# A change to a kernel

A Trainium2 kernel in raw Bass. Each change is traced through the code before it is run; then its result is given, and at the end why.

## The inputs

From the reference program:

~~~python
kernel_name = 'mk_recurrent_d1_jaxref_r8_50cd53'
~~~

The reference program's inputs, by name, type and shape:

~~~text
L0_attn_hidden_states: float32 [8, 512, 128]
L0_attn_Wq: float32 [256, 128]
L0_attn_bq: float32 [256]
L0_attn_Wk: float32 [256, 128]
L0_attn_bk: float32 [256]
L0_attn_Wv: float32 [256, 128]
L0_attn_bv: float32 [256]
L0_attn_Wo: float32 [128, 256]
L0_attn_bo: float32 [128]
L0_ffn_wq: float32 [128, 128]
L0_ffn_wk: float32 [128, 128]
L0_ffn_wv: float32 [128, 128]
L0_ffn_wp: float32 [128, 128]
L0_ffn_wo: float32 [128, 128]
L0_ffn_ln1_g: float32 [128]
L0_ffn_ln1_b: float32 [128]
L0_ffn_ln2_g: float32 [128]
L0_ffn_ln2_b: float32 [128]
L0_ffn_sel_w: float32 [128, 32]
L0_ffn_keys: float32 [32, 128, 128]
L0_ffn_values: float32 [32, 128, 128]
~~~

## The kernel

This version passes the check below. Parts that the changes do not touch are left out, as marked.

~~~python
from contextlib import ExitStack
import concourse.bass as bass
from concourse import mybir
F32 = mybir.dt.float32
FR = mybir.dt.float32r
U32 = mybir.dt.uint32
ALU = mybir.AluOpType
ACT = mybir.ActivationFunctionType
X = mybir.AxisListType.X
P = 128
B, S = 8, 512
T = S // P
H, HD = 16, 8
E, TOPK = 32, 4
NF = 59
RF = 2 * NF
RQ = RF + HD
RK = RQ + 1
QH = 4
NQ = H // QH
CE = S // P
NC = E // CE
USLOTS = 3
PSLOTS = 8
# ... lines 25 to 34 left out
STATS1, MEAN1, NORM1, STATS2, MEAN2, NORM2, XN, Z, Y, VM, MG0, QK, MG1, V, MG2 = range(15)
# ... lines 36 to 61 left out
    at = f[:, None] * np.arange(S)[None, :]
# ... lines 63 to 74 left out
def build(nc, x, Wq, bq, Wk, bk, Wv, bv, Wo, bo, wq, wk, wv, wp, wo, ln1_g, ln1_b, ln2_g, ln2_b,
          sel_w, keys, values, c_span, c_cos, c_sin, c_key, c_ident, c_pick, c_iota, out):
    spill = nc.dram_tensor("spill", (4, P, S), F32, kind="Internal").ap()
    spill_w = nc.dram_tensor("spill_w", (2, P, 2 * RF), F32, kind="Internal").ap()
    low_keys = nc.dram_tensor("low_keys", (P, NC, S), F32, kind="Internal").ap()
    low_vals = nc.dram_tensor("low_vals", (P, NC, S), F32, kind="Internal").ap()
    spill_row = nc.dram_tensor("spill_row", (NQ, QH * T, P), F32, kind="Internal").ap()
    spill_main = nc.dram_tensor("spill_main", (T, P), F32, kind="Internal").ap()
    with ExitStack() as ctx:
# ... lines 84 to 93 left out
        key_table = xres[0:RF, :, :].rearrange("p t d -> p (t d)")
        halves = [(rot_a, rot_b)[n // 4][:, n // 2 % 2, (n % 2) * 2 * P:(n % 2 + 1) * 2 * P] for n in range(6)]
        WqA, WkA, WvA, WoT = (v.rearrange("p (c n) -> p c n", c=2) for v in halves[0:4])
        WoA, span = halves[4], halves[5][:, 0:2 * RF]
        wpF, bo_row = rot_b[:, 1, 0:P], rot_b[:, 1, P:2 * P]
        prob = sb("prob", [P, PSLOTS, S])
        biasA = sb("biasA", [P, 3, 2])
        wqk = sb("wqk", [P, P])
        wvo = sb("wvo", [P, P + 1])
        y_bias = sb("y_bias", [P, 1])
        bqbk = sb("bqbk", [P, 1])
        out_bias = sb("out_bias", [P, P])
# ... lines 106 to 108 left out
        keys_hi = sb("keys_hi", [P, E, P], FR)
        vals_hi = sb("vals_hi", [P, E, P], FR)
        cosT = sb("cosT", [RF, S])
        sinT = sb("sinT", [RF, S])
        pick = sb("pick", [2 * E, E], FR)
        iota = sb("iota", [P, TOPK, E])
        turn_w = sb("turn_w", [P, NQ, 2 * RF], FR)
# ... lines 116 to 120 left out
        carrier = sb("carrier", [P, 1])
# ... lines 122 to 132 left out
        u_hi = sb("u_hi", [P, USLOTS, QH, S], FR)
        u_lo = sb("u_lo", [P, USLOTS, QH, S], FR)
        w_hi, w_lo = u_lo[:, 0, 0, 0:2 * RF], u_lo[:, 0, 1, 0:2 * RF]
        def keys_lo(e):
            return u_lo[:, 1, e // CE % QH, e % CE * P:(e % CE + 1) * P]
        def vals_lo(e):
            return u_lo[:, 2, e // CE % QH, e % CE * P:(e % CE + 1) * P]
        vals_low_stage = u_hi[:, 0:2, :, :].rearrange("p u g i -> p (u g) i")
        keys_low_stage = u_lo[:, 1:3, :, :].rearrange("p u g i -> p (u g) i")
        q_hi, q_lo, k_hi, k_lo = (prob[:, 3 + n, :].bitcast(FR) for n in range(4))
        k_hi4 = sb("k_hi4", [P, USLOTS, QH, S], FR)
        k_lo4 = sb("k_lo4", [P, USLOTS, QH, S], FR)
# ... lines 145 to 148 left out
        mainrow = u_hi[0:1, USLOTS - 1, 0, :]
        ones_row = sb("ones_row", [1, P], FR)
        smain = sb("smain", [P, T, P])
        rmain = sb("rmain", [P, T])
        oT = sb("oT", [P, S])
        rhead = sb("rhead", [P, T, QH])
# ... lines 155 to 166 left out
        pick32 = gate[0:2 * E, 0, :]
        gateT = sb("gateT", [2 * E, S], FR)
        hid = prob[:, 0:3, :]
# ... lines 170 to 172 left out
        moeT = oT
        ps_turn = ps("ps_turn", [P, 2, S])
        ps_guard = ps("ps_guard", [P, 2, S])
        ps_score = ps("ps_score", [P, 2, S])
        ps_acc = ps("ps_acc", [P, 2, S])
        acc, mis = ps_acc[:, 0, :], ps_acc[:, 1, :]
        names = ("w_in x_in setup_pe setup_dve w_spilled w_turned dve_order xn_ready z_ready xnT_ps zT_ps xnT_ready "
# ... lines 180 to 186 stand in the diff
        s_kq = [s[f"kq{i}"] for i in range(NQ)]
        per = dict(x_in=16, xn_ready=1, z_ready=1, xnT_ps=1, zT_ps=1, xnT_ready=1, xfT_ready=1,
                   proj_ps=6, proj_hi=2, proj_done=3, y_ready=1, qk_spilled=64, q_turned=16 * 12, kq=64,
                   turn_ps=2 * H, rot_done=2 * H, u_sum=H, u_hi_done=H, u_lo_done=H, guard_ps=NT, max_done=NT,
                   maxT_ps=NQ, maxT_done=NQ, row_in=16 * NQ, row_out=16 * NQ, mainrow_out=16, score_ps=NT + T, exp_done=NT + T, pv_done=NQ * T + T,
                   oT_done=NQ, oTT_ps=NQ, attn_done=NQ, mg_ps=T, mmax_done=T + 1, mmaxT_ps=1, mmaxT_done=1,
                   mainrow_in=16, main_done=1, attnT_ps=1, attnT_ready=1, wo_ps=1, src2_ready=1, z2T_ps=1,
                   x2T_ready=1, x2_hi_done=1, x2_lo_done=1, hid_hi_done=E, hid_lo_done=E, lo_in=16, logit_ps=1, logit_ready=1, esel_done=1, gate_ready=1, gateT_ps=1, gateT_hi=1, gateT_done=1,
                   hid_ps=E, relu_done=E, gsel_ps=E, hg_done=E, moe_done=E, moeT_ready=1, moeTT_ps=1,
                   final_ready=1, fvar_ready=2, fvar_eps=2, frstd_ready=2, bvar_ready=1, bvar_eps=1, brstd_ready=1, vm_done=2, silu_in=1, esig_done=1, batch_done=1, stored=16, x_free=1, inverted=T, scaled=1, multiplied=1, xn_kept=1)
        FLINK, NLINK = 3 + (MAIN_OUT < CUT), 18
        NW = 28 * 16
# ... lines 199 to 203 left out
        mg_bank = (ps_guard[:, 0, :], ps_guard[:, 1, :], ps_turn[:, 1, :], ps_turn[:, 0, :])
# ... lines 205 to 209 left out
        def _(eng):
            def load(dst, src):
                eng.dma_start(dst, src).then_inc(s["w_in"], 16)
# ... lines 213 to 220 left out
            load(bo_row, bo.partition_broadcast(P))
# ... lines 222 to 229 left out
            load(key_table, c_key)
            load(pick32, c_pick)
            load(iota[:, :, :], c_iota.rearrange("p (k e) -> p k e", k=TOPK))
            eng.dma_start(prob[:, :, :].rearrange("p c (e h) -> p (c e) h", h=P), keys.rearrange("e d h -> d e h"))\
                .then_inc(s["keys_in"], 16)
            eng.wait_ge(s["setup_dve"], 6)
            eng.dma_start(spill_w[0], w_hi.bitcast(F32)).then_inc(s["w_spilled"], 16)
            eng.dma_start(spill_w[1], w_lo.bitcast(F32)).then_inc(s["w_spilled"], 16)
# ... lines 238 to 243 left out
            def low_weights(b):
                for c in range(QH, NC):
                    for done, dst, src, name in (("hid_ps", 1, low_keys, "keys_lo_in"),
                                                 ("moe_done", 2, low_vals, "vals_lo_in")):
                        eng.wait_ge(s[done], b * per[done] + CE * (c - QH + 1))
                        eng.dma_start(u_lo[:, dst, c % QH, :].bitcast(F32), src[:, c, :])\
                            .then_inc(s[f"{name}{c}"], 16)
            def quad_rows(q, parts):
                for dst, part in parts:
                    src = spill[part].rearrange("(q g d) i -> q d g i", g=QH, d=HD)[q]
                    eng.dma_start(dst[RF:RQ, q % USLOTS, :, :].bitcast(F32), src).then_inc(s_kq[q], 16)
            def guard_row(b, q):
# ... lines 256 to 260 left out
                eng.dma_start(u_hi[RQ:RK, q % USLOTS, :, :].bitcast(F32),
                              spill_row[q].rearrange("(o g t) i -> o g (t i)", o=1, g=QH)).then_inc(s["row_in"], 16)
            def front(b, beside):
                def wait(name, k):
                    eng.wait_ge(s[name], b * per[name] + k)
                wait("proj_done", 2)
                for n, src in enumerate((q_hi, q_lo, k_hi, k_lo)):
                    eng.dma_start(spill[n], src.bitcast(F32)).then_inc(s["qk_spilled"], 16)
                wait("qk_spilled", 64)
                for g in range(QH):
                    for r, part in enumerate((0, 1, 0)):
                        src = spill[part].rearrange("(q g d) i -> g d q i", g=QH, d=HD)[g]
                        eng.dma_start(turn_q[32 * g + HD * r:32 * g + HD * (r + 1), :, :].bitcast(F32), src)\
                           .then_inc(s["q_turned"], 16)
                quad_rows(0, ((u_hi, 0), (u_lo, 1), (k_hi4, 2), (k_lo4, 3)))
                for q in range(1, USLOTS):
                    quad_rows(q, ((k_hi4, 2), (k_lo4, 3)))
                if beside:
                    low_weights(b - 1)
                wait("mmaxT_done", 1)
                eng.dma_start(spill_main, mainrowT[:, :].bitcast(F32)).then_inc(s["mainrow_out"], 16)
                if beside:
                    eng.wait_ge(s["moe_done"], b * per["moe_done"])
                wait("mainrow_out", 16)
                eng.dma_start(mainrow.bitcast(F32), spill_main.rearrange("(o t) i -> o (t i)", o=1))\
                    .then_inc(s["mainrow_in"], 16)
                for q in range(1, USLOTS):
                    quad_rows(q, ((u_hi, 0), (u_lo, 1)))
                guard_row(b, 0)
            def early(b):
# ... lines 291 to 294 left out
                quad_rows(NQ - 1, ((u_hi, 0), (u_lo, 1), (k_hi4, 2), (k_lo4, 3)))
# ... lines 296 to 299 left out
            def batch(b, more):
# ... lines 301 to 309 left out
                if more:
                    front(b + 1, True)
# ... lines 312 to 314 left out
                wait("batch_done", 2)
                eng.dma_start(out[b].rearrange("(t p) d -> p t d", p=P), res[:, :, :]).then_inc(s["stored"], 16)
            def load_x(b):
                eng.dma_start(xin[:, :, :], x[b].rearrange("(t p) d -> p t d", p=P)).then_inc(s["x_in"], 16)
            for c in range(0, NC, 2):
                eng.wait_ge(s["weights_lo"], c + 2)
                eng.dma_start(prob[:, c:c + 2, :].rearrange("p c (e h) -> p (c e) h", h=P),
# ... lines 322 to 328 stand in the diff
            early(0)
            with eng.Fori(0, B - 1) as b:
                batch(b, True)
            batch(B - 1, False)
            eng.wait_ge(s["stored"], 16 * (B + 1))
        @block.tensor
        def _(eng):
            mm, tr = eng.matmul, eng.transpose
            eng.wait_ge(s["w_in"], NW)
            for c in range(2):
                tr(ps_turn[:, 0, c * P:(c + 1) * P], WoA[:, c * P:(c + 1) * P], ident[:, :])
            tail = mm(ps_turn[:, 1, 0:2 * RF], wpF, span, start=True, stop=True)
            tail.then_inc(s["setup_pe"], 1)
            eng.wait_ge(s["setup_dve"], 1)
            for c in range(2):
                mm(ps_score[:, 0, 0:P], WqA[:, c, :], WkA[:, c, :], start=c == 0, stop=c == 1)
            for c in range(2):
                mm(ps_score[:, 1, 0:P], WvA[:, c, :], WoT[:, c, :], start=c == 0, stop=c == 1)
            for c in range(2):
                mm(ps_guard[:, 0, 0:1], WkA[:, c, :], biasA[:, 0, c:c + 1], start=c == 0, stop=c == 1)
            for c in range(2):
                mm(ps_guard[:, 1, 0:1], WqA[:, c, :], biasA[:, 1, c:c + 1], start=c == 0, stop=c == 1)
            for c in range(2):
                mm(mis[:, 0:1], biasA[:, 0, c:c + 1].to_broadcast([P, P]), biasA[:, 1, c:c + 1],
                   start=c == 0, stop=c == 1)
            for c in range(2):
                tail = mm(acc[:, 0:P], biasA[:, 2, c:c + 1].to_broadcast([P, P]), WoT[:, c, :],
                          start=c == 0, stop=c == 1)
            tail.then_inc(s["setup_pe"], 1)
            eng.wait_ge(s["setup_dve"], 12)
            eng.wait_ge(s["w_turned"], 12 * 16)
            def front(b, at):
                def wait(name, k):
                    eng.wait_ge(s[name], b * per[name] + k)
                if at == XN:
                    wait("xn_ready", 1)
                    for t in range(T):
                        tail = tr(ps_turn[:, 0, t * P:(t + 1) * P], xn[:, t, :], ident[:, :])
                    tail.then_inc(s["xnT_ps"], 1)
                if at == Z:
                    wait("z_ready", 1)
                    for t in range(T):
                        tail = tr(ps_turn[:, 1, t * P:(t + 1) * P], zn[:, t, :], ident[:, :])
                    tail.then_inc(s["zT_ps"], 1)
                if at == Y:
                    wait("xnT_ready", 1)
                    mm(ps_turn[:, 0, :], wqk[:, :], xnT[:, :], start=True, stop=True).then_inc(s["proj_ps"], 1)
                    wait("xfT_ready", 1)
                    values_main(b, 0)
                if at == VM:
                    wait("y_ready", 1)
                    values_main(b, 1)
                if at == QK:
                    wait("vm_done", 2)
                    mm(ps_turn[:, 0, :], wqF[:, :], xfT[:, :], start=True, stop=True).then_inc(s["proj_ps"], 1)
                    mm(ps_turn[:, 1, :], wkF[:, :], xfT[:, :], start=True, stop=True).then_inc(s["proj_ps"], 1)
                if at == V:
                    wait("proj_done", 1)
                    for t in range(T):
                        tail = mm(ps_turn[:, 0, t * P:(t + 1) * P], xfT[:, t * P:(t + 1) * P], wvF[:, :],
                                  start=t == 0, stop=t == T - 1, skip_group_check=True)
                    tail.then_inc(s["proj_ps"], 1)
                if at == MG0:
                    main_guard(b, 0)
                if at == MG1:
                    main_guard(b, 1)
                if at == MG2:
                    wait("proj_done", 2)
                    main_guard(b, 2)
            def main_guard(b, m):
                mm(mg_bank[m], yT[:, m * P:(m + 1) * P], xnT[:, :], start=True, stop=True).then_inc(s["mg_ps"], 1)
            def values_main(b, c):
                for t in range(2 * c, 2 * c + 2):
                    tail = mm(ps_turn[:, 1 - c, (t % 2) * (P + 1):(t % 2 + 1) * (P + 1)],
                              xnT[:, t * P:(t + 1) * P], wvo[:, :], start=t % 2 == 0, stop=t % 2 == 1,
                              skip_group_check=True)
                tail.then_inc(s["proj_ps"], 1)
            def turn(b, h):
# ... lines 407 to 414 left out
                rows = slice(32 * g, 32 * g + 3 * HD)
                mm(ps_turn[0:RF, 0, :], turn_w[rows, h // QH, 0:RF], turn_q[rows, h // QH, :],
# ... lines 417 to 419 left out
                mm(ps_turn[0:RF, 1, :], turn_w[rows, h // QH, RF:2 * RF], turn_q[rows, h // QH, :],
                   start=True, stop=True).then_inc(s["turn_ps"], 1)
            def guard(b, n):
# ... lines 423 to 434 left out
                mm(ps_guard[:, guard_bank(n), :], u_hi[0:RQ, q % USLOTS, g, ib * P:(ib + 1) * P],
                   k_hi4[0:RQ, q % USLOTS, g, :], start=True, stop=True).then_inc(s["guard_ps"], 1)
            def row_max(b, q):
# ... lines 438 to 448 left out
                tr(mis[0:QH * T, 0:P], rowmax[:, q % 2, :], ident[:, :]).then_inc(s["maxT_ps"], 1)
            def beside(b, e):
# ... lines 451 to 455 left out
                if e == MAIN_ROW:
                    wait("mmax_done", T + 1)
                    tr(mis[0:T, 0:P], mmax[:, 2, :], ident[:, :]).then_inc(s["mmaxT_ps"], 1)
# ... lines 459 to 465 left out
            def batch(b, more):
                def wait(name, k):
                    eng.wait_ge(s[name], b * per[name] + k)
                for tick in range(TICKS):
# ... lines 470 to 485 left out
                    if 2 <= m < 2 * T + 2 and m % 2 == 0:
                        jb = m // 2 - 1
                        wait("exp_done", jb + 1)
                        if jb == 0:
                            wait("final_ready", 1)
                        for ib in range(T):
                            tail = mm(ps_acc[:, ib // 2, (ib % 2) * (P + 1):(ib % 2 + 1) * (P + 1)],
# ... lines 493 to 495 left out
                        tail.then_inc(s["pv_done"], 1)
# ... lines 497 to 499 left out
                    if 0 <= n < NT:
# ... lines 501 to 509 left out
                        mm(o, k_hi4[0:RQ, slot, g, ko], u_lo[0:RQ, slot, g, :], start=False, stop=False)
                        mm(o, k_lo4[0:RK, slot, g, ko], u_hi[0:RK, slot, g, :], start=False, stop=True)\
# ... lines 512 to 518 left out
                    if n >= 0 and n % 4 == 0 and n // 4 < NQ * T:
# ... lines 520 to 527 left out
                        for g in range(QH):
                            c = (QH * q + g) * (HD + 1)
                            tail = mm(acc[32 * g:32 * g + 32, :], vhead[:, jb, c:c + 32],
                                      prob[:, pslot(4 * m + g), :], start=jb == 0, stop=jb == T - 1)
                        tail.then_inc(s["pv_done"], 1)
                    n = tick - SCORE_AT - 21
                    if n >= 0 and n % 16 == 0 and n // 16 < NQ:
# ... lines 535 to 539 left out
                        for t in range(T):
                            tail = tr(mis[:, t * P:(t + 1) * P], oT[:, t * P:(t + 1) * P], ident[:, :])
                        tail.then_inc(s["oTT_ps"], 1)
                wait("attn_done", NQ)
                for t in range(T):
                    tail = tr(mis[:, t * P:(t + 1) * P], attn[:, t, :, :].rearrange("p h d -> p (h d)"), ident[:, :])
                tail.then_inc(s["attnT_ps"], 1)
                if more:
                    wait("max_done", NT)
                    front(b + 1, MG0)
                wait("attnT_ready", 1)
                for t in range(T):
                    tail = mm(acc[:, t * P:(t + 1) * P], attnT[:, t * P:(t + 1) * P], woF[:, :],
                              start=t == 0, stop=t == T - 1, skip_group_check=True)
                tail.then_inc(s["wo_ps"], 1)
                if more:
                    front(b + 1, QK)
                    front(b + 1, MG1)
                wait("src2_ready", 1)
                for t in range(T):
                    tail = tr(mis[:, t * P:(t + 1) * P], zn[:, t, :], ident[:, :])
                tail.then_inc(s["z2T_ps"], 1)
                wait("x2T_ready", 1)
                for t in range(T):
                    tail = mm(acc[:, t * E:(t + 1) * E], x2T[:, t * P:(t + 1) * P], selF[:, :],
                              start=t == 0, stop=t == T - 1, skip_group_check=True)
                tail.then_inc(s["logit_ps"], 1)
                def hidden(e):
                    if e >= 2:
                        wait("relu_done", e - 1)
                    if e % CE == 0 and (e == 0 or e >= QH * CE):
                        eng.wait_ge(s[f"keys_lo_in{max(e // CE, QH - 1)}"], b * per["lo_in"] + 16)
                    o = ps_score[:, e % 2, :]
                    mm(o, keys_hi[:, e, :], x2_hi, start=True, stop=False)
                    mm(o, keys_lo(e), x2_hi, start=False, stop=False)
                    if e == 0:
                        wait("x2_lo_done", 1)
                    mm(o, keys_hi[:, e, :], x2_lo, start=False, stop=True).then_inc(s["hid_ps"], 1)
                def gate_row(e):
                    if e >= 1:
                        wait("hg_done", e)
                    mm(ps_guard[:, 0, :], pick[:, e:e + 1].to_broadcast([2 * E, P]), gateT[:, :],
                       start=True, stop=True).then_inc(s["gsel_ps"], 1)
                if more:
                    front(b + 1, V)
                wait("x2_hi_done", 1)
                hidden(0)
                hidden(1)
                if more:
                    front(b + 1, MG2)
                wait("gate_ready", 1)
                for t in range(T):
                    tail = tr(mis[0:E, t * P:(t + 1) * P], gate[:, t, :], ident[:, :])
                tail.then_inc(s["gateT_ps"], 1)
                wait("gateT_done", 1)
                if more:
                    eng.wait_ge(s["mmax_done"], (b + 1) * per["mmax_done"] + 1)
                for e in range(E + LAG):
# ... lines 598 to 603 left out
                    if e >= LAG:
                        f = e - LAG
                        if f % CE == 0 and (f == 0 or f >= QH * CE):
                            eng.wait_ge(s[f"vals_lo_in{max(f // CE, QH - 1)}"], b * per["lo_in"] + 16)
                        wait("hid_hi_done", f + 1)
                        if f == 0:
                            wait("logit_ready", 1)
                        mm(acc, vals_hi[:, f, :], hid_hi[f % 3], start=f == 0, stop=False)
                        mm(acc, vals_lo(f), hid_hi[f % 3], start=False, stop=False)
                        wait("hid_lo_done", f + 1)
                        mm(acc, vals_hi[:, f, :], hid_lo[f % 3], start=False, stop=f == E - 1)\
# ... lines 615 to 617 left out
                if more:
                    eng.wait_ge(s["maxT_done"], (b + 1) * per["maxT_done"] + 1)
                wait("moeT_ready", 1)
                for t in range(T):
                    tail = tr(mis[:, t * P:(t + 1) * P], moeT[:, t * P:(t + 1) * P], ident[:, :])
                tail.then_inc(s["moeTT_ps"], 1)
            for at in range(MG2 + 1):
# ... lines 625 to 630 stand in the diff
        @block.vector
# ... lines 632 to 668 stand in the diff
                ins.then_inc(s["dve_order"], 1)
                eng.wait_ge(s["dve_order"], chain[0] + links[0])
                if fixed:
                    eng.memset(carrier[:, :], 0.0)
            def norm_stats(src):
                for t in range(T):
                    i = eng.bn_stats(stats[:, t, :], src[:, t, :])
# ... lines 676 to 680 left out
            def norm_apply(dst, src, done):
                for t in range(T):
                    i = eng.tensor_scalar(dst[:, t, :], src[:, t, :], mv[:, t, 0:1], rstd[:, t:t + 1],
                                        ALU.subtract, ALU.mult)
                i.then_inc(s[done], 1)
            def front(b, at):
                def wait(name, k):
                    eng.wait_ge(s[name], b * per[name] + k)
                if at == STATS1:
                    wait("x_in", 16)
                    norm_stats(xin)
                if at == MEAN1:
                    norm_mean("fvar_ready")
                if at == NORM1:
                    wait("frstd_ready", 1)
                    norm_apply(xn, xin, "xn_ready")
                if at == STATS2:
                    wait("xn_ready", 1)
                    eng.memset(carrier[:, :], 0.0)
                    norm_stats(xn)
                if at == MEAN2:
                    norm_mean("fvar_ready")
                if at == NORM2:
                    wait("frstd_ready", 2)
                    norm_apply(zn, xn, "z_ready")
                if at == Z:
                    wait("zT_ps", 1)
                    eng.tensor_scalar(xfT[:, :], ps_turn[:, 1, :], lnF[:, 0:1], lnF[:, 1:2], ALU.mult, ALU.add)\
                        .then_inc(s["xfT_ready"], 1)
                if at == QK:
                    for n, (lo, hi) in enumerate(((q_lo, q_hi), (k_lo, k_hi))):
                        wait("proj_hi", n + 1)
                        eng.tensor_tensor(lo, ps_turn[:, n, :], hi.bitcast(F32), ALU.subtract)\
                            .then_inc(s["proj_done"], 1)
                if at == Y:
                    values_main(b, 0)
                if at == VM:
                    values_main(b, 1)
                if at == V:
                    wait("proj_ps", 6)
                    eng.tensor_copy(vhead[:, :, 0:H * (HD + 1)].rearrange("p t (h c) -> p t h c", h=H)[:, :, :, 0:HD],
                                    ps_turn[:, 0, :].rearrange("p (t h c) -> p t h c", t=T, h=H))\
                        .then_inc(s["proj_done"], 1)
                if at in (MG0, MG1, MG2):
                    main_max(b, (MG0, MG1, MG2).index(at))
            def values_main(b, c):
                eng.wait_ge(s["proj_ps"], b * per["proj_ps"] + 2 + c)
                pv = ps_turn[:, 1 - c, 0:2 * (P + 1)].rearrange("p (t n) -> p t n", t=2)
                eng.tensor_copy(vmain[:, 2 * c:2 * c + 2, 0:P], pv[:, :, 0:P])
                eng.tensor_scalar(cmain[:, 2 * c:2 * c + 2], pv[:, :, P], bqbk[:, 0:1], None, ALU.add)\
                    .then_inc(s["vm_done"], 1)
# ... lines 732 to 734 left out
            def turn(b, h, n):
# ... lines 736 to 741 left out
                eng.tensor_tensor(rot[0:RF, h % 2, :], ps_turn[0:RF, n, :], table[:, :], ALU.mult)\
                    .then_inc(s["rot_done"], 1)
            def guard(b, n):
# ... lines 745 to 750 left out
                eng.tensor_reduce(rowmax[:, q % 2, n % NT1:n % NT1 + 1], ps_guard[:, guard_bank(n), :], X, ALU.max)\
                    .then_inc(s["max_done"], 1)
            def beside(b, e):
                def wait(name, k):
                    eng.wait_ge(s[name], b * per[name] + k)
                if e == MG3 + 1:
                    main_max(b, 3)
                    wait("mmax_done", T)
                    wait("vm_done", 2)
                    link(eng.tensor_tensor(mmax[:, 1, :], mmax[:, 0, :], cmain[:, :], ALU.add))
                    eng.tensor_tensor(mmax[:, 2, :], cmain[:, :], mmax[:, 1, :], ALU.subtract)\
# ... lines 762 to 767 left out
            def step(b, tick, more):
                def wait(name, k):
                    eng.wait_ge(s[name], b * per[name] + k)
                for at in (STATS1, MEAN1, NORM1, STATS2, MEAN2, NORM2, Z, Y, VM):
                    if more and tick == FRONT_AT[at] + (at > NORM2):
                        if at == NORM1:
                            wait("xn_kept", 1)
                        front(b + 1, at)
                if tick == MAIN_OUT:
                    wait("pv_done", T)
                    wait("scaled", 1)
                    for c in range(2):
                        pa = ps_acc[:, c, 0:2 * (P + 1)].rearrange("p (t n) -> p t n", t=2)
                        i = eng.reciprocal(rmain[:, 2 * c:2 * c + 2], pa[:, :, P])
                    link(i)
                    for t in range(T):
                        o = (t % 2) * (P + 1)
                        i = eng.scalar_tensor_tensor(smain[:, t, :], ps_acc[:, t // 2, o:o + P], rmain[:, t:t + 1],
                                                     out_bias[:, :], ALU.mult, ALU.add)
# ... lines 787 to 794 left out
                if n >= 0 and n % 16 == 0 and n // 16 < NQ:
                    q = n // 16
                    wait("oTT_ps", q + 1)
                    pt = mis.rearrange("p (t g r) -> p t g r", t=T, g=QH)
                    link(eng.reciprocal(rhead[:, :, :], pt[:, :, :, HD]))
                    eng.tensor_tensor(attn[:, :, QH * q:QH * q + QH, :], pt[:, :, :, 0:HD],
                                      rhead[:, :, :].unsqueeze(3).to_broadcast([P, T, QH, HD]), ALU.mult)\
                        .then_inc(s["attn_done"], 1)
            def finish(b, tick):
                def wait(name, k):
                    eng.wait_ge(s[name], b * per[name] + k)
                if tick == DENOM:
                    wait("esig_done", 1)
                    wait("stored", 16)
                    link(eng.tensor_scalar(res[:, :, :], oT[:, :].rearrange("p (t d) -> p t d", t=T), 1.0, None,
                                           ALU.add))
# ... lines 811 to 813 left out
            def batch(b, more):
# ... lines 815 to 820 left out
                wait("wo_ps", 1)
                link(eng.tensor_tensor(src2[:, :, :], acc.rearrange("p (t d) -> p t d", t=T), src2[:, :, :], ALU.add))
# ... lines 823 to 825 left out
                norm_apply(zn, src2, "src2_ready")
                wait("z2T_ps", 1)
                eng.tensor_scalar(x2T, mis, lnF[:, 2:3], lnF[:, 3:4], ALU.mult, ALU.add)\
                    .then_inc(s["x2T_ready"], 1)
                if more:
                    front(b + 1, QK)
                wait("logit_ps", 1)
                eng.tensor_scalar(selx[:, :, :], acc[:, 0:T * E].rearrange("p (t e) -> p t e", t=T), -87.0, None,
                                ALU.max).then_inc(s["logit_ready"], 1)
                if more:
                    front(b + 1, MG0)
                    front(b + 1, MG1)
                wait("esel_done", 1)
                link(eng.tensor_scalar(selx[:, :, :], sel[:, :, :], 1.0, None, ALU.add))
# ... lines 840 to 851 left out
                link(eng.tensor_reduce(selx[:, :, :], hit[:, :, :, :].rearrange("p t k e -> p t e k"), X, ALU.add))
                eng.tensor_tensor(gate[:, :, :], sel[:, :, :], selx[:, :, :], ALU.mult).then_inc(s["gate_ready"], 1)
                wait("gateT_hi", 1)
                eng.tensor_tensor(gateT[E:2 * E, :], mis[0:E, :], gateT[0:E, :].bitcast(F32), ALU.subtract)\
                    .then_inc(s["gateT_done"], 1)
                for e in range(E):
                    if more and e == 0:
                        front(b + 1, V)
                        front(b + 1, MG2)
# ... lines 861 to 864 left out
                    eng.tensor_tensor(hid[:, e % 3, :], ps_guard[:, 0, :], hid[:, e % 3, :], ALU.mult)\
                        .then_inc(s["hg_done"], 1)
                wait("moeTT_ps", 1)
                eng.tensor_tensor(src2[:, :, :], mis.rearrange("p (t d) -> p t d", t=T), src2[:, :, :], ALU.add)\
                    .then_inc(s["final_ready"], 1)
                wait("final_ready", 2)
                eng.tensor_scalar(attn[:, :, :, :].rearrange("p t h d -> p t (h d)"), src2[:, :, :], -87.0, None, ALU.max)\
                    .then_inc(s["silu_in"], 1)
                for tick in range(CUT):
                    finish(b, tick)
# ... lines 875 to 895 stand in the diff
                step(0, tick, True)
            assert links[0] == FLINK, links[0]
            with eng.Fori(0, B - 1) as b:
                batch(b, True)
            batch(B - 1, False)
        @block.scalar
        def _(eng):
            def front(b, at):
                def wait(name, k):
                    eng.wait_ge(s[name], b * per[name] + k)
                if at == XN:
                    wait("xnT_ps", 1)
                    eng.activation(xnT[:, :], ps_turn[:, 0, :], ACT.Copy).then_inc(s["xnT_ready"], 1)
                if at == Y:
                    wait("proj_ps", 1)
                    eng.activation(yT[:, :], ps_turn[:, 0, :], ACT.Identity, bias=y_bias[:, 0:1])\
                        .then_inc(s["y_ready"], 1)
                if at == QK:
                    for n, hi in enumerate((q_hi, k_hi)):
                        wait("proj_ps", n + 4)
                        eng.activation(hi, ps_turn[:, n, :], ACT.Copy).then_inc(s["proj_hi"], 1)
            def upper(b, h):
# ... lines 918 to 921 left out
                if q >= USLOTS:
                    wait("score_ps", T + NT1 * (q - USLOTS + 1))
                eng.activation(u_hi[0:RF, q % USLOTS, h % QH, :], rot_a[0:RF, h % 2, :], ACT.Copy)\
                    .then_inc(s["u_hi_done"], 1)
            def row_max(b, q):
# ... lines 927 to 931 left out
                eng.activation(rowmaxT[:, q % 2, :], mis[0:QH * T, 0:P], ACT.Copy, scale=-1.0)\
                    .then_inc(s["maxT_done"], 1)
            def beside(b, e):
                def wait(name, k):
                    eng.wait_ge(s[name], b * per[name] + k)
                if e == MAIN_ROW:
                    wait("mmaxT_ps", 1)
                    eng.activation(mainrowT[:, :], mis[0:T, 0:P], ACT.Copy).then_inc(s["mmaxT_done"], 1)
# ... lines 940 to 944 left out
            def batch(b, more):
                def wait(name, k):
                    eng.wait_ge(s[name], b * per[name] + k)
                for tick in range(TICKS):
                    for at in (XN, Y):
                        if more and tick == FRONT_AT[at] + 1:
                            front(b + 1, at)
                    if tick == KEEP:
                        wait("batch_done", 1)
                        eng.activation(xres[:, :, :], xin[:, :, :], ACT.Copy).then_inc(s["x_free"], 1)
                        eng.activation(src2[:, :, :], xn[:, :, :], ACT.Copy).then_inc(s["xn_kept"], 1)
# ... lines 956 to 958 left out
                    if 0 <= m < 2 * T and m % 2 == 0:
                        jb = m // 2
                        wait("score_ps", jb + 1)
                        eng.activation(prob[:, main_slot(jb), :], ps_score[:, jb % 2, :], ACT.Exp, scale=MAIN_SCALE)\
                            .then_inc(s["exp_done"], 1)
                    n = tick - SCORE_AT
                    if 0 <= n < NT:
# ... lines 966 to 969 left out
                        eng.activation(prob[:, pslot(n), :], ps_score[:, bank_of(n), :], ACT.Exp, scale=HEAD_SCALE)\
# ... lines 971 to 977 left out
                    if n >= 0 and n % 16 == 0 and n // 16 < NQ:
# ... lines 979 to 982 left out
                        eng.activation(oT[:, :], acc, ACT.Copy).then_inc(s["oT_done"], 1)
                wait("attnT_ps", 1)
                eng.activation(attnT[:, :], mis, ACT.Copy).then_inc(s["attnT_ready"], 1)
                if more:
                    front(b + 1, QK)
                wait("x2T_ready", 1)
                eng.activation(x2_hi, x2T, ACT.Copy).then_inc(s["x2_hi_done"], 1)
                wait("logit_ready", 1)
                eng.activation(sel[:, :, :], selx[:, :, :], ACT.Exp, scale=-1.0)\
                    .then_inc(s["esel_done"], 1)
                for e in range(E + 1):
                    if more and e < E:
                        beside(b + 1, e)
                    if e < E:
                        wait("hid_ps", e + 1)
                        if e >= 3:
                            wait("hid_lo_done", e - 2)
                        eng.activation(hid[:, e % 3, :], ps_score[:, e % 2, :], ACT.Relu).then_inc(s["relu_done"], 1)
                    if e == 1:
                        wait("gateT_ps", 1)
                        eng.activation(gateT[0:E, :], mis[0:E, :], ACT.Copy).then_inc(s["gateT_hi"], 1)
                    if e >= 1:
                        f = e - 1
                        wait("hg_done", f + 1)
                        if f >= 3:
                            wait("moe_done", f - 2)
                        eng.activation(hid_hi[f % 3], hid[:, f % 3, :], ACT.Copy).then_inc(s["hid_hi_done"], 1)
                wait("moe_done", E)
                eng.activation(moeT[:, :], acc, ACT.Copy).then_inc(s["moeT_ready"], 1)
                wait("silu_in", 1)
# ... lines 1013 to 1029 stand in the diff
                    eng.wait_ge(s["low_spilled"], 32)
                beside(0, e)
            with eng.Fori(0, B - 1) as b:
                batch(b, True)
            batch(B - 1, False)
        @block.gpsimd
        def _(eng):
            eng.memset(minus_half[:, :], -0.5).then_inc(s["half_set"], 1)
            eng.memset(eps[:, :], EPS).then_inc(s["half_set"], 1)
# ... lines 1039 to 1044 stand in the diff
                wait(side + "var_ready", n)
                eng.tensor_tensor(var_eps[:, :], mv[:, :, 1], eps[:, :], ALU.add).then_inc(s[side + "var_eps"], 1)
                wait(side + "var_eps", n)
                eng.tensor_tensor(rstd[:, :], var_eps[:, :], minus_half[:, :], ALU.pow)\
                   .then_inc(s[side + "rstd_ready"], 1)
            def add(b, h):
                eng.wait_ge(s["rot_done"], b * per["rot_done"] + 2 * h + 2)
                eng.tensor_tensor(rot_a[0:RF, h % 2, :], rot_a[0:RF, h % 2, :], rot_b[0:RF, h % 2, :], ALU.add)\
                   .then_inc(s["u_sum"], 1)
            def low(b, h):
# ... lines 1055 to 1058 left out
                if q >= USLOTS:
                    wait("score_ps", T + NT1 * (q - USLOTS + 1))
                eng.tensor_tensor(u_lo[0:RF, q % USLOTS, h % QH, :], rot_a[0:RF, h % 2, :],
                                  u_hi[0:RF, q % USLOTS, h % QH, :].bitcast(F32), ALU.subtract)\
                   .then_inc(s["u_lo_done"], 1)
            def beside(b, e):
# ... lines 1065 to 1067 left out
                if p >= 0 and p % 4 == 2 and p // 4 < PRE:
                    add(b, p // 4)
            def head(b, h):
                if PRE <= h + 1 < H:
                    add(b, h + 1)
                low(b, h)
            def batch(b, more):
# ... lines 1075 to 1082 left out
                wait("x2_hi_done", 1)
                eng.tensor_tensor(x2_lo, x2T, x2_hi.bitcast(F32), ALU.subtract).then_inc(s["x2_lo_done"], 1)
                for e in range(E):
                    if more:
                        beside(b + 1, e)
                    wait("hid_hi_done", e + 1)
                    if e >= 3:
                        wait("moe_done", e - 2)
                    eng.tensor_tensor(hid_lo[e % 3], hid[:, e % 3, :], hid_hi[e % 3].bitcast(F32), ALU.subtract)\
                       .then_inc(s["hid_lo_done"], 1)
                wait("silu_in", 1)
                eng.tensor_tensor(src2[:, :, :], src2[:, :, :], smain[:, :, :], ALU.mult).then_inc(s["scaled"], 1)
                for h in range(QH, HCUT):
                    if more:
                        head(b + 1, h)
                    if h == MULTIPLY:
                        wait("inverted", T)
                        wait("scaled", 2)
                        eng.tensor_tensor(res[:, :, :], src2[:, :, :], res[:, :, :], ALU.mult)\
                           .then_inc(s["multiplied"], 1)
                    if h == ADD:
                        wait("multiplied", 1)
# ... lines 1105 to 1110 stand in the diff
                head(0, h)
            with eng.Fori(0, B - 1) as b:
                batch(b, True)
            batch(B - 1, False)
_INS = ['L0_attn_hidden_states', 'L0_attn_Wq', 'L0_attn_bq', 'L0_attn_Wk', 'L0_attn_bk', 'L0_attn_Wv', 'L0_attn_bv',
        'L0_attn_Wo', 'L0_attn_bo', 'L0_ffn_wq', 'L0_ffn_wk', 'L0_ffn_wv', 'L0_ffn_wp', 'L0_ffn_wo', 'L0_ffn_ln1_g',
        'L0_ffn_ln1_b', 'L0_ffn_ln2_g', 'L0_ffn_ln2_b', 'L0_ffn_sel_w', 'L0_ffn_keys', 'L0_ffn_values']
# ... lines 1118 to 1134 left out
~~~

## The check

Each version is built for the chip and then run in the instruction-level simulator with its race detector on. The run must end, and the outputs must be finite and agree with the reference within bounds. A version can fail by a data race, a semaphore race, a deadlock, NaN or inf, wrong values, a read of memory that it has not written, or a refusal by the build. The simulator fills memory that was never written with NaN and refuses most reads of bytes that still belong to an earlier tile. The race detector takes semaphore waits and drains, with what follows from them, as order. Queue order serves between TensorE's matmuls and transposes, except in the row-tile case below; on another engine it does not order a compute instruction's write after an earlier compute instruction's read, whatever the distance. It also counts as data races, when nothing orders them, two engines on one PSUM bank and 32-partition quadrant, reads included; two matmuls from different row tiles of one tiling mode into one bank and quadrant; and two Pool instructions in which different Q7 cores both read or both write the same 16 partitions, the cores being counted from each operand's start partition. A wait on an engine's compute instruction covers its earlier compute instructions. Most reads of SBUF or PSUM bytes last written under another tensor's name are refused, padding included.

## Change 1, to the kernel above

~~~diff
--- before.py
+++ after.py
@@ -180,7 +180,7 @@
                  "xfT_ready proj_ps proj_hi proj_done y_ready qk_spilled q_turned kq0 kq1 kq2 kq3 turn_ps rot_done "
                  "u_sum u_hi_done u_lo_done guard_ps max_done maxT_ps maxT_done row_out row_in score_ps exp_done pv_done "
                  "oT_done oTT_ps attn_done mg_ps mmax_done mmaxT_ps mmaxT_done mainrow_out mainrow_in main_done attnT_ps "
-                 "attnT_ready wo_ps src2_ready z2T_ps vm_done x2T_ready x2_hi_done x2_lo_done hid_hi_done hid_lo_done keys_in vals_in0 vals_in1 vals_in2 vals_in3 weights_hi weights_lo low_spilled keys_lo_in3 keys_lo_in4 keys_lo_in5 keys_lo_in6 keys_lo_in7 vals_lo_in3 vals_lo_in4 vals_lo_in5 vals_lo_in6 vals_lo_in7 logit_ps logit_ready esel_done gate_ready gateT_ps gateT_hi gateT_done "
+                 "attnT_ready wo_ps src2_ready z2T_ps vm_done x2T_ready x2_hi_done x2_lo_done hid_hi_done hid_lo_done keys_in vals_in0 vals_in1 vals_in2 vals_in3 weights_hi weights_lo vals_split k_tables low_spilled keys_lo_in3 keys_lo_in4 keys_lo_in5 keys_lo_in6 keys_lo_in7 vals_lo_in3 vals_lo_in4 vals_lo_in5 vals_lo_in6 vals_lo_in7 logit_ps logit_ready esel_done gate_ready gateT_ps gateT_hi gateT_done "
                  "hid_ps relu_done gsel_ps hg_done moe_done moeT_ready moeTT_ps fvar_ready fvar_eps frstd_ready bvar_ready bvar_eps brstd_ready final_ready silu_in esig_done batch_done stored half_set x_free scaled multiplied inverted xn_kept memset_done").split()
         s = {n: sem(n) for n in names}
         s_vals_in = [s[f"vals_in{i}"] for i in range(NC // 2)]
@@ -322,7 +322,7 @@
                               values[CE * c:CE * c + 2 * CE].rearrange("e h d -> h e d"))\
                     .then_inc(s_vals_in[c // 2], 16)
             eng.dma_start(low_keys, keys_low_stage.bitcast(F32)).then_inc(s["low_spilled"], 16)
-            eng.wait_ge(s["weights_lo"], 2 * NC)
+            eng.wait_ge(s["vals_split"], NC)
             eng.dma_start(low_vals, vals_low_stage.bitcast(F32)).then_inc(s["low_spilled"], 16)
             eng.wait_ge(s["low_spilled"], 32)
             front(0, False)
@@ -625,6 +625,7 @@
                 front(0, at)
             for e in range(E):
                 beside(0, e)
+            eng.wait_ge(s["k_tables"], 1)
             with eng.Fori(0, B - 1) as b:
                 batch(b, True)
             batch(B - 1, False)
@@ -632,37 +633,9 @@
         def _(eng):
             def setup(ins):
                 ins.then_inc(s["setup_dve"], 1)
-            eng.memset(k_hi4[96:P, :, :, :].bitcast(F32), 1.0).then_inc(s["memset_done"], 1)
-            eng.memset(k_lo4[96:P, :, :, :].bitcast(F32), 0.0).then_inc(s["memset_done"], 1)
             eng.memset(vhead[:, :, :], 1.0).then_inc(s["memset_done"], 1)
             eng.memset(vmain[:, :, :], 1.0).then_inc(s["memset_done"], 1)
             eng.memset(ones_row[:, :].bitcast(F32), 1.0).then_inc(s["memset_done"], 1)
-            eng.wait_ge(s["memset_done"], 5)
-            eng.wait_ge(s["w_in"], NW)
-            eng.wait_ge(s["setup_pe"], 1)
-            setup(eng.tensor_copy(WoT[:, :, :], ps_turn[:, 0, 0:2 * P].rearrange("p (c n) -> p c n", c=2)))
-            setup(eng.tensor_copy(w_hi, ps_turn[:, 1, 0:2 * RF]))
-            setup(eng.tensor_copy(k_hi4[0:RF, 0, 0, :], key_table))
-            setup(eng.tensor_copy(pick[:, :], pick32))
-            eng.wait_ge(s["setup_dve"], 4)
-            setup(eng.tensor_tensor(w_lo, ps_turn[:, 1, 0:2 * RF], w_hi.bitcast(F32), ALU.subtract))
-            setup(eng.tensor_tensor(k_lo4[0:RF, 0, 0, :], key_table, k_hi4[0:RF, 0, 0, :].bitcast(F32),
-                                  ALU.subtract))
-            eng.wait_ge(s["setup_dve"], 6)
-            for i in range(1, USLOTS * QH):
-                eng.tensor_copy(k_hi4[0:RF, i // QH, i % QH, :], k_hi4[0:RF, 0, 0, :].bitcast(F32))
-                eng.tensor_copy(k_lo4[0:RF, i // QH, i % QH, :], k_lo4[0:RF, 0, 0, :].bitcast(F32))
-            eng.wait_ge(s["setup_pe"], 2)
-            setup(eng.tensor_copy(wqk[:, :], ps_score[:, 0, 0:P]))
-            setup(eng.tensor_copy(wvo[:, 0:P], ps_score[:, 1, 0:P]))
-            setup(eng.tensor_copy(y_bias[:, :], ps_guard[:, 0, 0:1]))
-            setup(eng.tensor_copy(wvo[:, P:P + 1], ps_guard[:, 1, 0:1]))
-            setup(eng.tensor_copy(bqbk[:, :], mis[:, 0:1]))
-            setup(eng.tensor_tensor(out_bias[:, :], acc[:, 0:P], bo_row, ALU.add))
-            eng.wait_ge(s["setup_dve"], 12)
-            eng.memset(carrier[:, :], 0.0).then_inc(s["batch_done"], 1)
-            eng.memset(rhead[:, :, :], 0.0).then_inc(s["stored"], 16)
-            eng.memset(rmain[:, :], 0.0).then_inc(s["final_ready"], 1)
             links, chain = [0], [0]
             def link(ins, fixed=False):
                 links[0] += 1
@@ -875,21 +848,43 @@
                     if more:
                         step(b + 1, tick, True)
                 assert links[0] == NLINK or not more, links[0]
-            for at in range(MG2 + 1):
+            for at in range(XN):
                 front(0, at)
-                if at == NORM2:
-                    for c in range(NC):
-                        eng.wait_ge(s["weights_hi"], c + 1)
-                        e = slice(CE * c, CE * c + CE)
-                        eng.tensor_tensor(keys_low_stage[:, c, :], prob[:, c, :],
-                                        keys_hi[:, e, :].bitcast(F32).rearrange("p e h -> p (e h)"), ALU.subtract)\
-                            .then_inc(s["weights_lo"], 1)
+            eng.wait_ge(s["memset_done"], 3)
+            eng.wait_ge(s["half_set"], 4)
+            eng.wait_ge(s["w_in"], NW)
+            eng.wait_ge(s["setup_pe"], 1)
+            setup(eng.tensor_copy(WoT[:, :, :], ps_turn[:, 0, 0:2 * P].rearrange("p (c n) -> p c n", c=2)))
+            setup(eng.tensor_copy(w_hi, ps_turn[:, 1, 0:2 * RF]))
+            setup(eng.tensor_copy(k_hi4[0:RF, 0, 0, :], key_table))
+            setup(eng.tensor_copy(pick[:, :], pick32))
+            eng.wait_ge(s["setup_dve"], 4)
+            setup(eng.tensor_tensor(w_lo, ps_turn[:, 1, 0:2 * RF], w_hi.bitcast(F32), ALU.subtract))
+            setup(eng.tensor_tensor(k_lo4[0:RF, 0, 0, :], key_table, k_hi4[0:RF, 0, 0, :].bitcast(F32),
+                                  ALU.subtract))
+            eng.wait_ge(s["setup_dve"], 6)
+            for i in range(1, USLOTS * QH):
+                eng.tensor_copy(k_hi4[0:RF, i // QH, i % QH, :], k_hi4[0:RF, 0, 0, :].bitcast(F32))
+            eng.wait_ge(s["setup_pe"], 2)
+            setup(eng.tensor_copy(wqk[:, :], ps_score[:, 0, 0:P]))
+            setup(eng.tensor_copy(wvo[:, 0:P], ps_score[:, 1, 0:P]))
+            setup(eng.tensor_copy(y_bias[:, :], ps_guard[:, 0, 0:1]))
+            setup(eng.tensor_copy(wvo[:, P:P + 1], ps_guard[:, 1, 0:1]))
+            setup(eng.tensor_copy(bqbk[:, :], mis[:, 0:1]))
+            setup(eng.tensor_tensor(out_bias[:, :], acc[:, 0:P], bo_row, ALU.add))
+            eng.wait_ge(s["setup_dve"], 12)
+            eng.memset(carrier[:, :], 0.0).then_inc(s["batch_done"], 1)
+            eng.memset(rhead[:, :, :], 0.0).then_inc(s["stored"], 16)
+            eng.memset(rmain[:, :], 0.0).then_inc(s["final_ready"], 1)
+            for at in range(XN, MG2 + 1):
+                if at == QK:
                     for c in range(NC):
                         eng.wait_ge(s["weights_hi"], NC + c + 1)
                         e = slice(CE * c, CE * c + CE)
                         eng.tensor_tensor(vals_low_stage[:, c, :], prob[:, c, :],
-                                        vals_hi[:, e, :].bitcast(F32).rearrange("p e h -> p (e h)"), ALU.subtract)\
-                            .then_inc(s["weights_lo"], 1)
+                                          vals_hi[:, e, :].bitcast(F32).rearrange("p e h -> p (e h)"), ALU.subtract)\
+                            .then_inc(s["vals_split"], 1)
+                front(0, at)
             for e in range(E):
                 beside(0, e)
             for tick in range(CUT):
@@ -1013,17 +1008,22 @@
                 eng.activation(oT[:, :].rearrange("p (t d) -> p t d", t=T),
                                attn[:, :, :, :].rearrange("p t h d -> p t (h d)"), ACT.Exp, scale=-1.0)\
                     .then_inc(s["esig_done"], 1)
+            eng.wait_ge(s["setup_dve"], 6)
+            for i in range(1, USLOTS * QH):
+                tail = eng.activation(k_lo4[0:RF, i // QH, i % QH, :], k_lo4[0:RF, 0, 0, :].bitcast(F32), ACT.Copy)
+            tail.then_inc(s["k_tables"], 1)
             eng.wait_ge(s["keys_in"], 16)
             for c in range(NC):
                 eng.activation(keys_hi[:, CE * c:CE * c + CE, :].rearrange("p e h -> p (e h)"), prob[:, c, :], ACT.Copy)\
                     .then_inc(s["weights_hi"], 1)
-            for c in range(NC):
-                if c % 2 == 0:
-                    eng.wait_ge(s_vals_in[c // 2], 16)
-                eng.activation(vals_hi[:, CE * c:CE * c + CE, :].rearrange("p e h -> p (e h)"),
-                               prob[:, c, :], ACT.Copy).then_inc(s["weights_hi"], 1)
-            eng.wait_ge(s["weights_lo"], 2 * NC)
             for at in range(MG2 + 1):
+                if at == QK:
+                    for c in range(NC):
+                        if c % 2 == 0:
+                            eng.wait_ge(s_vals_in[c // 2], 16)
+                        eng.activation(vals_hi[:, CE * c:CE * c + CE, :].rearrange("p e h -> p (e h)"),
+                                       prob[:, c, :], ACT.Copy).then_inc(s["weights_hi"], 1)
+                    eng.wait_ge(s["vals_split"], NC)
                 front(0, at)
             for e in range(E):
                 if e == QUAD_AT:
@@ -1039,6 +1039,10 @@
             eng.wait_ge(s["half_set"], 2)
             eng.memset(var_eps[:, :], 0.0).then_inc(s["scaled"], 1)
             eng.wait_ge(s["scaled"], 1)
+            eng.memset(k_hi4[96:P, :, :, :].bitcast(F32), 1.0).then_inc(s["half_set"], 1)
+            eng.wait_ge(s["half_set"], 3)
+            eng.memset(k_lo4[96:P, :, :, :].bitcast(F32), 0.0).then_inc(s["half_set"], 1)
+            eng.wait_ge(s["half_set"], 4)
             def root(b, side, n):
                 def wait(name, k):
                     eng.wait_ge(s[name], b * per[name] + k)
@@ -1105,6 +1109,12 @@
                         eng.tensor_tensor(res[:, :, :], res[:, :, :], xres[:, :, :], ALU.add).then_inc(s["batch_done"], 1)
             root(0, "f", 1)
             root(0, "f", 2)
+            for c in range(NC):
+                eng.wait_ge(s["weights_hi"], c + 1)
+                e = slice(CE * c, CE * c + CE)
+                eng.tensor_tensor(keys_low_stage[:, c, :], prob[:, c, :],
+                                  keys_hi[:, e, :].bitcast(F32).rearrange("p e h -> p (e h)"), ALU.subtract)\
+                   .then_inc(s["weights_lo"], 1)
             for e in range(E):
                 beside(0, e)
             for h in range(QH, HCUT):
~~~

### Trace

1. The hunks, in order.
- Names: semaphores `vals_split` and `k_tables` are added.
- Sync: the `low_vals` spill waits `vals_split` >= 8 instead of `weights_lo` >= 16.
- Tensor: a wait on `k_tables` is added before the main loop.
- Vector, top: the `k_hi4`/`k_lo4` memsets and the whole setup block are removed.
- Vector, bottom: stages 0..5 (STATS1..NORM2) run first, then setup (waits `memset_done` 3, `half_set` 4), then stages XN..MG2 with the values split before QK. The keys split and the `k_lo4` replication are gone from this engine.
- Scalar: 11 `k_lo4` copies with `k_tables` are added, and the `vals_hi` rounding moves to just before QK.
- Pool: two memsets at partitions 96..127 are added, and the keys split follows `root(0, "f", 2)`.

2. Semaphore counts.
- `memset_done`: three increments remain (vhead, vmain, ones_row), matching 3.
- `half_set`: minus_half, eps, k_hi4 and k_lo4 make 4, all from Pool.
- `weights_lo`: now 8 from Pool. Sync asks c+2 for c=0,2,4,6, so 2,4,6,8.
- `weights_hi`: 16 from Scalar. Pool asks 1..8 and Vector asks 9..16.
- `vals_split`: 8 from Vector, asked by Sync and Scalar.

Each has one incrementing engine and no clear, so no wait can be met by a foreign increment.

3. Does the Vector reorder deadlock? STATS1 waits `x_in` 16. The first load of x is in omitted Sync lines; nothing printed puts it behind `setup_dve`, so no cycle can be claimed from it. NORM1 and NORM2 wait `frstd_ready` 1 and 2 from Pool's two `root` calls. Before them Pool waits only on its own `half_set` and `scaled`. The keys split stands after both roots, so Vector reaches setup without needing Scalar.

4. The next ring: Scalar waits `setup_dve` 6, then `keys_in`, then gives `weights_hi` 1..8. Pool gives `weights_lo` 1..8, and Sync, itself past `setup_dve` 6, loads the values pairs. Scalar meanwhile runs XN and Y before touching values. Tensor needs `setup_dve` 12 and `w_turned`; both come from Vector and Sync without values.

Vector's Z, Y, VM and MG0 need `zT_ps`, `proj_ps` 2 and 3, and the first `mg_ps`. Tensor's VM needs `y_ready`, which Scalar gives in Y, ahead of its values block. Then Scalar does `vals_hi` c=0..7, Vector subtracts each, Scalar waits `vals_split` 8, and both go to QK. Tensor's QK needs only `vm_done` 2, already given. The ring is acyclic.

5. `prob` reuse. For c=0 Scalar reads prob 0, Pool waits `weights_hi` 1 and reads it too; Sync overwrites prob 0..1 after `weights_lo` 2. Scalar's read is ordered through Pool's wait. The middle trip c=4 needs 6, and the last, c=6, needs 8: same chain. The values arrive with `s_vals_in`, Scalar rounds, and Vector waits 8+c+1. Next, q_hi..k_lo are prob 3..6: Scalar writes q_hi only after `vals_split` 8, which covers its own and Vector's reads. Vector's q_lo (prob 4) follows `proj_hi`, hence also the vals reads.

6. Can the earlier XN, Z, Y, VM and MG0 outputs collide with values still in `prob`, or with the staging in u_hi and u_lo? Declarations of xnT, yT, xfT are omitted. However, `step` and Scalar's `batch` run XN..VM for b+1 among the ticks where prob, u_hi and u_lo serve the scores. MG0 writes through `main_max`, whose body is unseen.

7. k tables. Pool writes rows 96..127 of both tensors. Vector's first copy into rows 0..117 follows `half_set` 4, so overlapping rows 96..117 are ordered. Row 126 keeps 1.0 and 0.0. Vector fills k_hi4 i=1..11 after `setup_dve` 6; later setup instructions raise it to 12, for which Tensor waits. Scalar's k_lo4 i=1, 6, 11 read [0:118, 0, 0, :], written by Vector before `setup_dve` 6, and write slots whose memset is ordered through Vector's `half_set` wait.

8. Who reads k_lo4 before `k_tables`? `guard` shows a `k_hi4` matmul with start and stop both True; the score matmuls with `k_lo4` lie in `batch`, after the wait. `tail` is the last of 11 copies, and a wait on it covers the earlier ones. Sync's quad rows go to 118..125, disjoint from 0..117, and follow `proj_done` 2, hence the memsets.

9. Pool core question: memsets starting at partition 96 use different cores from operations starting at 0. The `scaled` wait closes the var_eps memset, `half_set` 3 and 4 separate the new ones from each other and from `root`. The keys split has all operands starting at partition 0, in SBUF, so the PSUM prohibition does not apply. The ScalarE copies read and write SBUF; `low` already has Pool writing an FR result of the same form.

10. Staging. keys_low_stage is u_lo slots 1..2, while w_hi and w_lo sit in slot 0: disjoint. Sync spills keys after `weights_lo` 8 (the last loop wait), and values after `vals_split` 8. Reuse stays behind `low_spilled` 32, for Sync directly and for Scalar at QUAD_AT. Pool's `low` has hidden waits, but it reads u_hi that Scalar writes.

11. Setup moved behind NORM2: key_table lives in xres, pick32 in gate, weights in rot_a, rot_b. Stages 0..5 write xn, zn, stats, mv, rstd, carrier; no printed alias joins these. lnF is first used in Z, after `w_in` NW. y_bias reaches Scalar through `setup_dve` 12, Tensor, then `proj_ps` 1.

12. Carrier: STATS2's memset and setup's memset are both on Vector, with `setup_dve` waits between them. The number of `link` calls is unchanged, so the FLINK assertion is unaffected. PSUM: Tensor's XN into ps_turn follows `setup_dve` 12, after every setup read of PSUM.

13. Weighing. No cycle, unordered pair or unwritten read emerged. The riskiest new access is Scalar's `k_lo4` replication read by the score matmuls; `eng.wait_ge(s["k_tables"], 1)` closes it. The remaining doubt is in omitted lines, chiefly the first x load and hidden aliases. The forecast is that the version should pass.

Verdict before the run: it passes the check (chance of passing: 86 in 100).

### Result

The version passed the check.

## Why change 1 passed

A near version failed with a data race:

~~~text
RaceCondition: Serialization hazard (Pool instruction with Q7 core 0 writing SBUF partitions 96-111 then Pool instruction with Q7 core 6 writing SBUF partitions 96-111): the earlier instruction is Pool instruction #9 and engine Pool is only synchronized with Pool instructions through #7 when the current instruction issues; two Q7 cores both reading, or both writing, the same 16 SBUF partitions at the same time can corrupt data and hang the Pool engine (seen on trn2 hardware). Make the Pool engine wait for the earlier instruction's completion before it issues the current one.
Earlier instruction:
[cut]
~~~

From that version to this one:

~~~diff
--- before.py
+++ after.py
@@ -851,5 +851,6 @@
             for at in range(XN):
                 front(0, at)
-            eng.wait_ge(s["memset_done"], 5)
+            eng.wait_ge(s["memset_done"], 3)
+            eng.wait_ge(s["half_set"], 4)
             eng.wait_ge(s["w_in"], NW)
             eng.wait_ge(s["setup_pe"], 1)
@@ -1039,6 +1040,8 @@
             eng.memset(var_eps[:, :], 0.0).then_inc(s["scaled"], 1)
             eng.wait_ge(s["scaled"], 1)
-            eng.memset(k_hi4[96:P, :, :, :].bitcast(F32), 1.0).then_inc(s["memset_done"], 1)
-            eng.memset(k_lo4[96:P, :, :, :].bitcast(F32), 0.0).then_inc(s["memset_done"], 1)
+            eng.memset(k_hi4[96:P, :, :, :].bitcast(F32), 1.0).then_inc(s["half_set"], 1)
+            eng.wait_ge(s["half_set"], 3)
+            eng.memset(k_lo4[96:P, :, :, :].bitcast(F32), 0.0).then_inc(s["half_set"], 1)
+            eng.wait_ge(s["half_set"], 4)
             def root(b, side, n):
                 def wait(name, k):
~~~

The easiest place to break was Pool's new pair of memsets, `k_hi4[96:P, ...]` and `k_lo4[96:P, ...]`. Q7 cores are counted from the operand's start partition, so in an operand starting at 96 core 0 writes partitions 96-111, while in an operand starting at 0 core 6 writes them. The message states the rule: two cores both writing the same 16 partitions need a completion wait between the instructions.

In the near version both memsets incremented `memset_done`, and Pool waited on neither. Its message names a Pool instruction with core 0 writing 96-111, then one with core 6 writing 96-111, with Pool synchronized only through #7 when the earlier one is #9. The earlier one is one of the two memsets, the only printed Pool instructions whose operand starts at 96; the printed part does not say which. The later one starts at partition 0 and is likely `root`'s `var_eps` add; the printed part names no source line.

Here the memsets increment `half_set`, and Pool itself waits `half_set` 3 and then 4 before anything in `root` can issue. `eng.wait_ge(s["scaled"], 1)` already separates the earlier full-partition memset of `var_eps` from the first of them. Vector's wait moved with the increments: `memset_done` 3 plus `half_set` 4, so its first writes to `k_hi4` and `k_lo4` stay ordered after Pool's.

The trace in hindsight. The forecast was right. Step 9 decided it: it named the different cores at start 96 and start 0, and quoted the `scaled` and `half_set` 3 and 4 waits that close them.

One detail is false: step 11 lists `rstd` among the writes of Vector's stages 0..5, but Pool's `root` writes it and those stages only read it. The step's conclusion does not change. Steps 3, 6 and 10 rested partly on omitted lines: the first load of x, the body of `main_max`, and the hidden waits of `low`. The run found no deadlock and no race there in the simulator; it settles nothing about the chip. Step 13 called the `k_lo4` replication the riskiest access; the near version's run shows that the Pool memsets of step 9 were the place that broke.

To carry over. When a memset starting at a nonzero partition moves to Pool, count its Q7 cores from its own start partition and check that Pool itself has a wait for its completion or an explicit drain before the next Pool instruction that writes those partitions from another start.
